# A change to a kernel

A Trainium2 kernel in Tile. Each change is traced through the code before it is run; then its result is given, and at the end why.

## The inputs

From the reference program:

~~~python
kernel_name = 'mk_sandwich_d2_jaxref_r8_966fe1'
~~~

The reference program's inputs, by name, type and shape:

~~~text
L0_attn_hidden_states: float32 [2, 512, 512]
L0_attn_W_in: float32 [2048, 512]
L0_attn_conv_w: float32 [1024, 4]
L0_attn_conv_b: float32 [1024]
L0_attn_W_x: float32 [64, 1024]
L0_attn_W_dt: float32 [1024, 32]
L0_attn_b_dt: float32 [1024]
L0_attn_A_log: float32 [1024, 16]
L0_attn_D: float32 [1024]
L0_attn_W_out: float32 [512, 1024]
L0_ffn_gate_qweight: int32 [64, 1376]
L0_ffn_gate_scales: float16 [4, 1376]
L0_ffn_gate_zeros: int32 [4, 172]
L0_ffn_up_qweight: int32 [64, 1376]
L0_ffn_up_scales: float16 [4, 1376]
L0_ffn_up_zeros: int32 [4, 172]
L0_ffn_down_qweight: int32 [172, 512]
L0_ffn_down_scales: float16 [11, 512]
L0_ffn_down_zeros: int32 [11, 64]
L1_attn_Wq: float32 [512, 16, 32]
L1_attn_bq: float32 [16, 32]
L1_attn_Wk: float32 [512, 16, 1]
L1_attn_bk: float32 [16, 1]
L1_attn_Wv: float32 [512, 16, 1]
L1_attn_bv: float32 [16, 1]
L1_ffn_gate_w: float32 [512, 8]
L1_ffn_up_w: float32 [512, 1024]
L1_ffn_down_w: float32 [1024, 512]
L1_ffn_fc1_w: float32 [512, 256]
L1_ffn_fc2_w: float32 [256, 512]
L1_ffn_expert_w: float32 [256, 256]
L1_ffn_ln_gamma: float32 [512]
L1_ffn_ln_beta: float32 [512]
~~~

## The kernel

This version passes the check below. Parts that the changes do not touch are left out, as marked.

~~~python
from contextlib import ExitStack
import concourse.bass as bass
import concourse.tile as tile
from concourse import mybir
from concourse.bass import ts
from concourse.masks import make_identity
from concourse._compat import with_exitstack
F32 = mybir.dt.float32
F16 = mybir.dt.float16
I32 = mybir.dt.int32
AF = mybir.ActivationFunctionType
ALU = mybir.AluOpType
AX = mybir.AxisListType
PSUM = bass.MemoryType.PSUM
DRAM = bass.MemoryType.DRAM
P = 128
B = 2
S = 512
H = 512
NT = B * S // P
TB = S // P
KH = H // P
D_IN = 1024
NCH = D_IN // P
N_ST = 16
R_DT = 32
R_B, R_C = 32, 48
N_ROW = R_C + N_ST
KCONV = 4
NG = 2
NGI = N_ST // NG
INTER = 1376
PACK = 8
IC = [min(P, INTER - i * P) for i in range((INTER + P - 1) // P)]
HD = 16
NH = 32
INT, LAT, NE = 1024, 256, 8
PW = 2 * P
NP = (INTER + PW - 1) // PW
CUTS = [(0, 2), (2, 4), (4, NP)]
# ... lines 41 to 46 left out
):
    nc = tc.nc
    def pool(scope, name, bufs=1, space=None):
        kw = {"space": space} if space is not None else {"reuse_waits": "tile"}
        return scope.enter_context(tc.tile_pool(name=name, bufs=bufs, **kw))
    const = pool(ctx, "const")
# ... lines 53 to 55 left out
    wst = pool(ctx, "wst", 3)
    x = []
    for t in range(NT):
        xt = xpool.tile([P, H], F32, tag=f"x{t}", name=f"x{t}")
        x.append(xt)
    def load_x(b):
        for t in range(b * TB, (b + 1) * TB):
            (nc.scalar if t % 2 and not b else nc.sync).dma_start(out=x[t], in_=x_in[ts(t, P), :])
    load_x(0)
    ident = const.tile([P, P], F32, name="ident")
    make_identity(nc, ident)
    mhalf = const.tile([P, TB], F32, name="mhalf")
    nc.gpsimd.memset(mhalf, -0.5)
    half = const.tile([P, TB], F32, name="half")
    nc.gpsimd.memset(half, 0.5)
    mhalf3 = const.tile([P, TB, 3], F32, name="mhalf3")
    nc.gpsimd.memset(mhalf3, -0.5)
    NCP = KCONV + 2 + N_ST
    ch = const.tile([P, NCH, NCP], F32, name="ch")
    nc.gpsimd.dma_start(out=ch, in_=chan)
    wdt = const.tile([R_DT + 1, D_IN], F32, name="wdt")
    nc.gpsimd.dma_start(out=wdt, in_=W_dt)
    A = const.tile([P, NCH, N_ST], F32, name="A")
    w48 = const.tile([P, KH, 3 * HD], F32, name="w48")
    b48 = const.tile([P, 3 * HD], F32, name="b48")
    wgt = const.tile([P, KH, NE], F32, name="wgt")
    issued = []
    def w4(src, name, chunks=KH, cols=PW):
        t_ = wst.tile([P, KH, PW], F32, tag="w4", name=name)
        issued.append(nc.sync.dma_start(out=t_[:, :chunks, :cols], in_=src))
        return t_
    def moments(srcs, name):
        mv = stat.tile([P, TB, 2], F32, tag="mv", name=f"mv_{name}")
        for i, s in enumerate(srcs):
            st = stat.tile([P, 6], F32, tag="st", name=f"st_{name}_{i}")
            nc.vector.bn_stats(st, s)
            nc.vector.bn_aggr(mv[:, i, :], st)
        return mv
    def rstd(mv, name, n=TB):
        ve = stat.tile([P, TB], F32, tag="ve", name=f"ve_{name}")
        nc.vector.tensor_scalar(ve[:, :n], mv[:, :n, 1], 1e-5, None, ALU.add)
        rs = stat.tile([P, TB], F32, tag="rs", name=f"rs_{name}")
        nc.gpsimd.tensor_tensor(rs[:, :n], ve[:, :n], mhalf[:, :n], ALU.pow)
        return rs
    def minus_mean(mv, rs, name, n=TB, beside_scan=False):
        if beside_scan:
            nm = stat.tile([P, TB], F32, tag="nm", name=f"nm_{name}")
# ... lines 103 to 108 left out
        nm = stat.tile([P, TB], F32, tag="nm", name=f"nm_{name}")
# ... lines 110 to 113 left out
    def scale_bias(mv, name, n=TB):
        rs = rstd(mv, name, n)
        return rs, minus_mean(mv, rs, name, n)
    def apply(dst, src, rs, nm, i):
        nc.scalar.activation(
            dst, src, AF.Identity, bias=nm[:, i : i + 1], scale=rs[:, i : i + 1]
        )
    def xs(b):
        return x[b * TB : (b + 1) * TB]
# ... lines 123 to 136 left out
    def normed_T(b, dst, bank, xnew, name, **kw):
        norm_tiles(b, range(TB), dst, bank, xnew, name, **kw)
    scans, now = [], [0]
    pool_at = [-9]
    def pool_turn():
        while pool_at[0] == (now[0] - 1) // 2:
            yield 1
        pool_at[0] = (now[0] - 1) // 2
    wgu_d = dram.tile([P, 2, KH, INTER], F32, tag="wgu", name="wgu_d")
    wd_d = dram.tile([INTER, H], F32, tag="wd", name="wd_d")
    wfe_d = dram.tile([P, KH, LAT], F32, tag="wfe", name="wfe_d")
    def zeros(dz, zrs, ng, n, name):
        nw, m = n // PACK, ng * len(zrs)
        zw = dz.tile([P, nw], I32, tag="zw", name=f"zw_{name}")
        for i, zr in enumerate(zrs):
            nc.sync.dma_start(out=zw[i * ng : (i + 1) * ng], in_=zr)
        zi = dz.tile([P, nw, PACK], I32, tag="zi", name=f"zi_{name}")
# ... lines 154 to 157 left out
        zf = dz.tile([P, n], F16, tag="zf", name=f"zf_{name}")
        nc.vector.tensor_scalar(zf[:m], zi[:m].rearrange("p w e -> p (w e)"), 1.0, None, ALU.add)
        zd = dram.tile([m, n], F16, tag=f"zd_{name}", name=f"zd_{name}")
        nc.sync.dma_start(out=zd, in_=zf[:m])
        return [zd[i * ng : (i + 1) * ng] for i in range(len(zrs))]
    RG = P // PACK
    CW = CUTS[0][1] * PW
    def word_loads(parts, n0, n1, qw, z, s, step, eng, engz):
        def at(p0, m):
            return slice(p0, p0 + step * (m - 1) + 1, step)
        n = n1 - n0
        for p0, src, r0, r1, sc, zd in parts:
            eng.dma_start(out=qw[at(p0, r1 - r0), :n], in_=src[r0:r1, n0:n1])
        for rows_, dst, en in ((4, s, eng), (5, z, engz)):
            for part in parts:
                p0, r0, r1, rows = part[0], part[2], part[3], part[rows_]
                g0, g1 = r0 // RG, r1 // RG
                for ga, gb, m in ((g0, g1, RG), (g1, g1 + 1, r1 - g1 * RG)):
                    if m:
                        q0 = p0 + step * (ga * RG - r0)
                        en.dma_start(
                            out=dst[at(q0, (gb - ga) * m), :n],
                            in_=rows[ga:gb, n0:n1].unsqueeze(1).to_broadcast([gb - ga, m, n]),
                        )
    def nibble(q, qw, j):
        nc.vector.tensor_scalar(q, qw, 4 * j, 15, ALU.logical_shift_right, ALU.bitwise_and)
    class GateUpWords:
        def parts(self, zds):
            hp_ = KH * RG
            return [(0, gate_q, 0, hp_, gate_s, zds[0]), (1, up_q, 0, hp_, up_s, zds[1])]
        def cut(self, a, tiles, zds, eng, engz):
            n0, n1 = CUTS[a][0] * PW, min(CUTS[a][1] * PW, INTER)
            qw, z, s, q, w = tiles
            word_loads(self.parts(zds), n0, n1, qw, z, s, 2, eng, engz)
            return [(n0, n1, qw, z, s, q, w, j) for j in range(PACK)]
        def start(self, dq, zds, apart):
            def tl(dt, tag, bufs):
                return lambda name: dq.tile([P, CW], dt, tag=tag, name=f"{tag}_{name}", bufs=bufs)
            self.todo = []
            for a in range(2):
                nm = f"gu{a}"
                self.todo += self.cut(
                    a,
                    (tl(I32, "qw", 2)(nm), tl(F16, "z", 2)(nm), tl(F16, "s", 2)(nm),
                     tl(I32, "q", 4), lambda n: apart(n) or tl(F32, "w", 4)(n)),
                    zds, nc.gpsimd, nc.sync,
                )
        def last(self, tile_of, zds):
            assert not self.todo
            zs = tile_of(F16, 1, "zs_gu2", 2 * S)
            self.todo = self.cut(
                2,
                (tile_of(I32, 0, "qw_gu2"), zs[:, :S], zs[:, S:],
                 lambda n: tile_of(I32, 2 + int(n[-1]) % 2, f"q_{n}"),
                 lambda n: tile_of(F32, 4 + int(n[-1]) % 4, f"w_{n}")),
                zds, nc.sync, nc.sync,
            )
        def steps(self, eng=nc.vector):
            n0, n1, qw, z, s, q_, w_, j = self.todo.pop(0)
            n, nm = n1 - n0, f"gu{n0}_{j}"
            q = q_(nm)
            beside = bool(scans)
            if beside:
                eng = nc.gpsimd
            while beside and (now[0] % 2 == 0 or pool_at[0] == (now[0] - 1) // 2 - 1):
                yield 1
            nibble(q[:, :n], qw[:, :n], j)
            yield 2
            w = w_(nm)
            if eng is nc.vector:
                eng.tensor_sub(w[:, :n], q[:, :n], z[:, :n])
                yield 2
            else:
                nc.scalar.copy(w[:, :n], q[:, :n])
                yield 2
                if beside:
                    yield from pool_turn()
                eng.tensor_sub(w[:, :n], w[:, :n], z[:, :n])
                yield 1
                if beside:
                    yield from pool_turn()
            nc.gpsimd.tensor_mul(w[:, :n], w[:, :n], s[:, :n])
            if beside:
                yield 2
            hp_ = KH * RG
            rows = slice(j % 2 * hp_, (j % 2 + 1) * hp_)
            (nc.sync if beside else nc.gpsimd).dma_start(
                out=wgu_d[rows, :, j // 2, n0:n1].rearrange("r a n -> (r a) n"), in_=w[:, :n]
            )
            yield 2
        def word(self, eng=nc.vector):
            for _ in self.steps(eng):
                pass
    def once(dq):
        def tl(dt, tag, name, bufs=1):
            return dq.tile([P, CW], dt, tag=tag, name=name, bufs=bufs)
        def words(parts, n, name):
            qw, z, s = tl(I32, "qw", f"qw_{name}"), tl(F16, "z", f"z_{name}"), tl(F16, "s", f"s_{name}")
            word_loads(parts, 0, n, qw, z, s, 1, nc.sync, nc.sync)
            r = sum(part[3] - part[2] for part in parts)
            for j in range(PACK):
                q = tl(I32, "q", f"q_{name}_{j}", 2)
                nibble(q[:r, :n], qw[:r, :n], j)
                w = tl(F32, "w", f"w_{name}_{j}", 3)
                nc.vector.tensor_sub(w[:r, :n], q[:r, :n], z[:r, :n])
                nc.gpsimd.tensor_mul(w[:r, :n], w[:r, :n], s[:r, :n])
                yield j, w
        zdd = zeros(dq, [down_z], len(IC), H, "d")[0]
        nr = INTER // PACK
        wd_v = wd_d.rearrange("(r e) n -> e r n", e=PACK)
        for j, w in words([(0, down_q, 0, P, down_s, zdd)], H, "d0"):
            nc.sync.dma_start(out=wd_v[j, :P, :], in_=w[:, :H])
            yield
        m, hw = nr - P, H // 2
        parts = [
            (a * m, down_q[:, ts(a, hw)], P, nr, down_s[:, ts(a, hw)], zdd[:, ts(a, hw)])
            for a in range(2)
        ]
        for j, w in words(parts, hw, "d1"):
            for a in range(2):
                nc.sync.dma_start(out=wd_v[j, P:nr, ts(a, hw)], in_=w[a * m : (a + 1) * m, :hw])
            yield
        nc.sync.dma_start(out=w48[:, :, HD : 2 * HD], in_=Wk.rearrange("(k p) d -> p k d", p=P))
        nc.sync.dma_start(out=w48[:, :, 2 * HD :], in_=Wv.rearrange("(k p) d -> p k d", p=P))
        nc.sync.dma_start(out=b48[:, HD : 2 * HD], in_=bk.partition_broadcast(P))
        nc.sync.dma_start(out=b48[:, 2 * HD :], in_=bv.partition_broadcast(P))
        nc.sync.dma_start(out=wgt, in_=gate_w.rearrange("(k p) e -> p k e", p=P))
        wqs = [(w48[:, k, 0:HD], Wq[ts(k, P)]) for k in range(KH)]
        wqs.append((b48[:, 0:HD], bq.partition_broadcast(P)))
        for i, (dst, src) in enumerate(wqs):
            wq = tl(F32, "w", f"wq{i}", 3)[:, : HD * NH].rearrange("p (d h) -> p d h", h=NH)
            nc.sync.dma_start(out=wq, in_=src)
            nc.vector.tensor_reduce(dst, wq, AX.X, ALU.add)
            yield
    hTs, o16 = {}, {}
    def gu_weights(b, j):
        cols = slice(j * PW, min((j + 1) * PW, INTER))
        n = cols.stop - cols.start
        return [w4(wgu_d[:, a, :, cols], f"w{nm}{b}_{j}", KH, n) for a, nm in enumerate("gu")]
    def gu_proj(ps, w, e, m, hT):
        for kc in range(KH):
            nc.tensor.matmul(
                ps[:m], w[:, kc, e * P : e * P + m], hT[:, kc, :],
                start=(kc == 0), stop=(kc == KH - 1),
            )
        return ps
    def gptq_norm(b):
        mv = moments(o16[b], f"fo{b}")
        mv16 = stat.tile([P, TB, 2], F16, tag="mv16", name=f"mv16_{b}")
        nc.vector.tensor_copy(mv16, mv)
        ve = stat.tile([P, TB], F16, tag="ve16", name=f"ve16_{b}")
        nc.vector.tensor_scalar(ve, mv16[:, :, 1], 1.0013580322265625e-05, None, ALU.add)
        sd16 = stat.tile([P, TB], F16, tag="sd16", name=f"sd16_{b}")
        nc.gpsimd.tensor_tensor(sd16, ve, half, ALU.pow)
        rs = stat.tile([P, TB], F32, tag="rs", name=f"rs16_{b}")
# ... lines 313 to 318 left out
    def xT_tile(name):
        return xTp.tile([P, KH, S], F32, tag="xT", name=name)
    ORDERED = (
# ... lines 322 to 324 left out
    def pin():
        seen = nc.cur_bb.bb.instructions
        for ins in seen[behind.get("n", 0) :]:
            if ins.engine not in ORDERED:
                continue
            prev = behind.get(ins.engine)
            if prev is not None:
                tc.add_manual_dep(
# ... lines 333 to 336 left out
            behind[ins.engine] = ins
        behind["n"] = len(seen)
    def unpinned():
        behind.clear()
        behind["n"] = len(nc.cur_bb.bb.instructions)
    with ExitStack() as mamba:
        up_ = pool(mamba, "mu", 11)
        g0p = pool(mamba, "mg0", NCH)
        smp = pool(mamba, "msm")
        bcp = pool(mamba, "bc")
        jp = pool(mamba, "jp", 3)
        dtp = pool(mamba, "dtp", 2)
        dgp = pool(mamba, "dgp", 2)
        ps_m = pool(mamba, "pm", 2, PSUM)
        def new_u(name):
            return up_.tile([P, S], F32, tag="u", name=name)
        def new_g0(name):
            return g0p.tile([P, S], F32, tag="g0", name=name)
        def jrow(name):
            return jp.tile([P, S], F32, tag="j", name=name)
        def trow(name):
            return jp.tile([P, S], F32, tag="t", name=name, bufs=2)
        def mbank(name):
            return ps_m.tile([P, S], F32, tag="m", name=name)
        u = [[None] * NCH for _ in range(B)]
        g = [[None] * NCH for _ in range(B)]
        dtT, scr, xT = [], [], []
        for b in range(B):
            t_ = smp.tile([R_DT + 1, S], F32, tag=f"dtT{b}", name=f"dtT{b}")
            nc.gpsimd.memset(t_[R_DT : R_DT + 1, :], 1.0)
            dtT.append(t_)
        wx = smp.tile([P, NCH, N_ROW], F32, name="wx")
        nc.gpsimd.dma_start(out=wx, in_=W_x)
        pick = trow("pick")[:, : NG * P].rearrange("p (n q) -> p n q", n=NG)
        for n in range(NG):
            nc.gpsimd.tensor_copy(pick[:, n, :], ident[:, R_B + n : R_B + n + 1].to_broadcast([P, P]))
        Bbs = [[None] * NGI for _ in range(B)]
        Cbs = [[None] * NGI for _ in range(B)]
        st = {}
        def w_in(part, b, c):
            key = "w", part, b, c // 2
            if key not in st:
                st[key] = w4(W_in[part * NCH // 2 + c // 2], f"w_{'xg'[part]}{b}_{c // 2}")
            return st[key]
        def evict_x(c, ps, uc):
            nc.scalar.activation(
                uc, ps, AF.Identity,
                bias=ch[:, c, KCONV : KCONV + 1], scale=ch[:, c, KCONV - 1 : KCONV],
            )
        def conv(c, ps, uc):
            for s in range(1, KCONV):
                nc.vector.scalar_tensor_tensor(
                    uc[:, s:], ps[:, : S - s], ch[:, c, KCONV - 1 - s : KCONV - s],
                    uc[:, s:], ALU.mult, ALU.add,
                )
        def diag(k):
            c = k % NCH
            t_ = dgp.tile([P, P], F32, tag="dg", name=f"dg{k}")
            nc.scalar.activation(t_, ident, AF.Copy, scale=ch[:, c, KCONV + 1 : KCONV + 2])
            st["diag", k] = t_
        def ranks_of(b, c, i, ps):
            nc.tensor.matmul(
                ps[:, i, :], u[b][c][:, ts(i, P)], wx[:, c, :],
                start=(c == 0), stop=(c == NCH - 1),
            )
        def ranks_norm(b, ps):
            sq = jrow(f"sq{b}")[:, : TB * N_ROW].rearrange("p (i r n) -> p i r n", i=TB, n=N_ST)
            nc.scalar.activation(sq.rearrange("p i r n -> p i (r n)"), ps, AF.Square)
            yield 2
            ss = stat.tile([P, TB, 3], F32, tag="ss", name=f"ss{b}")
# ... lines 407 to 410 left out
            r = stat.tile([P, TB, 3], F32, tag="rr", name=f"rr{b}")
            eng = nc.gpsimd if b else nc.vector
            eng.tensor_scalar(r[:, :, 0], ss[:, :, 0], 1.0 / R_DT, 1e-6, ALU.mult, ALU.add)
            eng.tensor_scalar(r[:, :, 1:], ss[:, :, 1:], 1.0 / N_ST, 1e-6, ALU.mult, ALU.add)
            yield 1
            if b:
                nc.gpsimd.tensor_tensor(r, r, mhalf3, ALU.pow)
            else:
                nc.scalar.activation(r, r, AF.Sqrt)
                nc.vector.reciprocal(r, r)
            yield 3
            nb = jrow(f"nb{b}")[:, : TB * N_ROW].rearrange("p (i r) -> p i r", i=TB)
            eng = nc.gpsimd if b else nc.vector
            eng.tensor_mul(
                nb[:, :, :R_DT], ps[:, :, :R_DT], r[:, :, 0:1].to_broadcast([P, TB, R_DT])
# ... lines 426 to 432 left out
        def ranks_rows(b, pt):
            for i in range(TB):
                nc.tensor.transpose(pt[:N_ROW, ts(i, P)], st["nb", b][:, i, :], ident)
            return pt
        def ranks_out(b, pt):
            bc = st["bc"] = jrow(f"bc{b}")
            nc.scalar.copy(dtT[b][:R_DT, :], pt[:R_DT])
            if b:
                nc.scalar.copy(bc[R_B:N_ROW], pt[R_B:N_ROW])
            else:
                nc.vector.tensor_copy(bc[R_B:N_ROW], pt[R_B:N_ROW])
            sc = dram.tile([N_ROW - R_B, S], F32, tag=f"scr{b}", name=f"scr{b}")
            nc.sync.dma_start(out=sc, in_=bc[R_B:N_ROW])
            scr.append(sc)
        def states(b, gi, which="BC"):
            for lst, lo, nm in ((Bbs[b], 0, "B"), (Cbs[b], R_C - R_B, "C")):
                if nm not in which:
                    continue
                t_ = bcp.tile([P, NG, S], F32, tag=f"{nm}{gi}", name=f"{nm}{b}_{gi}")
                n0 = lo + gi * NG
                ins = nc.sync.dma_start(
                    out=t_, in_=scr[b][n0 : n0 + NG, :].partition_broadcast(P)
                )
                lst[gi] = t_
            return ins
        def dt_in(b, c, ps=None):
            ps = ps or mbank(f"pv{b}_{c}")
            nc.tensor.matmul(ps, wdt[:, ts(c, P)], dtT[b], start=True, stop=True)
            return ps
        def dt_out(b, c, ps):
            dt = dtp.tile([P, S], F32, tag="dt", name=f"dt{b}_{c}")
            nc.scalar.activation(dt, ps, AF.Softplus)
            st["dt", b, c] = dt
        gw = GateUpWords()
        with ExitStack() as p1:
            dq = pool(p1, "dq", 1)
            dz = pool(p1, "dz", 1)
            ps_1 = pool(p1, "p1mm", 2, PSUM)
            ps_r = pool(p1, "p1r", 1, PSUM)
            def bank1(i, name):
                return mbank(name) if i % 2 else ps_1.tile([P, S], F32, tag="mm", name=name)
            xT.append(xT_tile("xT0"))
            mvs, rn, xns, tps = {}, {}, {}, {}
            for i in range(TB + 2):
# ... lines 477 to 480 left out
                if 0 <= i - 1 < TB:
                    j = i - 1
                    rs = rn[j]
                    nm = minus_mean(mvs[j], rs, f"m0_{j}", 1)
                    xn = jrow(f"xn0_{j}")
                    apply(xn, x[j], rs, nm, 0)
                    tp = tps[j] = bank1(j, f"tp0_{j}").rearrange("p (k t) -> p k t", k=KH)
                    for kc in range(KH):
                        nc.tensor.transpose(tp[:, kc, :], xn[:, ts(kc, P)], ident)
                if 0 <= i - 2 < TB:
                    nc.scalar.copy(xT[0][:, :, ts(i - 2, P)], tps[i - 2])
            nc.scalar.activation(A, ch[:, :, KCONV + 2 :], AF.Exp)
            zds = zeros(dz, [gate_z, up_z], KH, INTER, "gu")
            apart = [f"gu{CUTS[1][0] * PW}_{j}" for j in range(PACK - 4, PACK)]
            gw.start(dq, zds, lambda n: new_g0(f"w_{n}") if n in apart else None)
            nc.vector.tensor_scalar(A, A, -1.0, None, ALU.mult)
            diag(0)
            pr = ps_r.tile([P, TB, S], F32, tag="psm", name="psm0")[:, :, :N_ROW]
            for c in range(NCH):
                w = w_in(0, 0, c)
                ps = bank1(c, f"px0_{c}")
                for k in range(KH):
# ... lines 503 to 505 left out
                    if k == 1 and c >= 2:
                        for i in range(TB):
                            ranks_of(0, c - 2, i, pr)
                uc = u[0][c] = new_u(f"u0_{c}")
                evict_x(c, ps, uc)
                early = [gw.steps() for _ in range(4 if c == 0 else 0)]
                for word in early:
                    next(word)
                for word in early[:2]:
                    next(word)
                conv(c, ps, uc)
                nc.scalar.activation(uc, uc, AF.Silu)
                for word in early:
                    for _ in word:
# ... lines 520 to 524 left out
            for i in range(TB):
                ranks_of(0, NCH - 2, i, pr)
            pg = mbank("pg0_0")
            for k in range(KH):
# ... lines 529 to 531 left out
            for i in range(TB):
                ranks_of(0, NCH - 1, i, pr)
            g[0][0] = new_g0("g0_0")
            nc.scalar.activation(g[0][0], pg, AF.Silu)
            root = stat.tile([P, 1], F32, tag="root", name="root", bufs=1)
# ... lines 537 to 549 left out
                    states(0, gi + 1, "B")
                if gi:
                    states(0, gi - 1, "C")
            states(0, NGI - 1, "C")
            last = states(0, 0, "B")
            gw.word()
            dt_out(0, 0, dt_in(0, 0, bank1(0, "pv0_0")))
            pin()
        g1p = pool(mamba, "mg1", 1)
        def g1_tile(dt, i, name, cols=S):
            return g1p.tile([P, cols], dt, tag=f"g1{i}", name=name)
        with ExitStack() as p2:
            bxp = pool(p2, "bx", 6)
            ps_y = pool(p2, "p2y", 1, PSUM)
            ps_du = pool(p2, "p2du", 1, PSUM)
            ps_da1 = pool(p2, "p2da1", 1, PSUM)
            ps_da0 = pool(p2, "p2da0", 1, PSUM)
            das = []
            for i, ps_da in enumerate((ps_da0, ps_da1)):
                da = ps_da.tile([P, NG, S], F32, tag=f"da{i}", name=f"da{i}")
                das.append(da)
            B0 = das[1]
            for n in range(NG):
                nc.tensor.matmul(
                    B0[:, n, :], pick[R_B : R_B + N_ST, n, :], st["bc"][R_B : R_B + N_ST],
# ... lines 575 to 578 left out
            scans.append(1)
            def spawn(gen, lag=0):
                jobs.append([now[0] + lag, gen])
            def tick():
                now[0] += 1
                for job in list(jobs):
                    if job[0] <= now[0]:
                        try:
                            job[0] = now[0] + next(job[1])
                        except StopIteration:
                            jobs.remove(job)
            def silu_of(dst, src, th, rows=P):
                nc.scalar.activation(th[:rows], src[:rows], AF.Tanh, scale=0.5)
                nc.scalar.mul(dst[:rows], src[:rows], 0.5)
                nc.scalar.activation(th[:rows], th[:rows], AF.Identity, bias=1.0)
                yield 2
                yield from pool_turn()
                nc.gpsimd.tensor_mul(dst[:rows], th[:rows], dst[:rows])
            turns = []
            def bank_free():
                return len(turns) < 2 or turns[-2][1] is not None
            def release(name):
                next(t for t in turns if t[0] == name)[1] = now[0]
            def bank(name):
                while not bank_free():
                    yield None
                turns.append([name, None])
                return mbank(name)
            MM = 0.86
            STEP = 3.5
            def in_proj(b, ps, w, e, k0=0):
                for k in range(k0, KH):
                    nc.tensor.matmul(
                        ps, w[:, k, ts(e, P)], xT[b][:, k, :], start=(k == 0), stop=(k == KH - 1)
                    )
                    yield MM
            def gate_job(b, c, ps):
                gc = g[b][c] = new_g0(f"g0_{c}") if b == 0 else g1_tile(F32, c, f"g1_{c}")
                release(f"pg{b}_{c}")
                yield from silu_of(gc, ps, trow(f"th{b}_{c}"))
            def gate(b, c):
                w = w_in(1, b, c)
                if c + 2 - c % 2 < NCH:
                    w_in(1, b, c + 2 - c % 2)
                if (b, c) == (0, 1):
                    turns.append([f"pg{b}_{c}", None])
                    ps = first_gate
                    yield from in_proj(b, ps, w, c % 2, KH - 1)
                else:
                    ps = yield from bank(f"pg{b}_{c}")
                    yield from in_proj(b, ps, w, c % 2)
                spawn(gate_job(b, c, ps), 2)
            def x_job(c, ps):
                uc = u[1][c] = new_u(f"u1_{c}")
                evict_x(c, ps, uc)
                yield 2
                conv(c, ps, uc)
                release(f"px1_{c}")
                yield 2
                th = trow(f"tu1_{c}")
                nc.scalar.activation(th, uc, AF.Tanh, scale=0.5)
                nc.scalar.activation(th, th, AF.Identity, bias=half[:, 0:1], scale=0.5)
                yield 2
                yield from pool_turn()
                nc.gpsimd.tensor_mul(uc, th, uc)
                st["u1", c] = now[0]
            def proj_x(c):
                w = w_in(0, 1, c)
                if c + 2 - c % 2 < NCH:
                    w_in(0, 1, c + 2 - c % 2)
                while now[0] < 2 * (NGI * (c - 3) + 4):
                    yield None
                ps = yield from bank(f"px1_{c}")
                yield from in_proj(1, ps, w, c % 2)
                spawn(x_job(c, ps), 2)
            def until(key, lag):
                while st.get(key, 1 << 30) + lag > now[0]:
                    yield None
            def norm_job(b, name):
                mv = stat.tile([P, TB, 2], F32, tag="mv", name=f"mv_{name}")
                for i, src in enumerate(xs(b)):
                    xn = jrow(f"xj_{name}_{i}")
                    nc.scalar.activation(
                        xn, src, AF.Identity, scale=-1.0 / H, accum_out=mv[:, i, 0:1]
                    )
                    yield 2
                    nc.scalar.activation(
                        xn, src, AF.Square, bias=mv[:, i, 0:1], accum_out=mv[:, i, 1:2]
                    )
                    yield 2
                yield from pool_turn()
                ve = stat.tile([P, TB], F32, tag="ve", name=f"ve_{name}")
                nc.gpsimd.tensor_scalar(ve, mv[:, :, 1], 1.0 / H, 1e-5, ALU.mult, ALU.add)
                rs = stat.tile([P, TB], F32, tag="rs", name=f"rs_{name}")
                nc.gpsimd.tensor_tensor(rs, ve, mhalf, ALU.pow)
                nm = stat.tile([P, TB], F32, tag="nm", name=f"nm_{name}")
                nc.gpsimd.tensor_mul(nm, mv[:, :, 0], rs)
                yield 3
                for i in range(TB):
                    yield 2
                    while i >= 2 and (name, i - 2, "free") not in st:
                        yield 1
                    xn = jrow(f"xn_{name}_{i}")
                    apply(xn, xs(b)[i], rs, nm, i)
                    st[name, i] = now[0]
                    st[name, i, "xn"] = xn
            def turned(name, dst):
                for i in range(TB):
                    lag = 1 if name == "f0" and i >= TB - 2 else 2
                    yield from until((name, i), lag)
                    tp = yield from bank(f"tp_{name}_{i}")
# ... lines 690 to 692 left out
                    def out(i=i, tp=tp):
                        nc.scalar.copy(dst[:, :, ts(i, P)], tp)
                        release(f"tp_{name}_{i}")
                        st[name, i, "free"] = st[name, "out"] = now[0]
                        yield 1
# ... lines 698 to 702 left out
            def ranks1_job(pm):
                sb = jrow("pr1")[:, : TB * N_ROW].rearrange("p (i r) -> p i r", i=TB)
                nc.scalar.copy(sb, pm)
                release("psm1")
                yield 2
                yield from ranks_norm(1, sb)
                st["nb1"] = now[0]
            def ranks1():
                yield from until(("u1", NCH - 1), 3)
                pm = yield from bank("psm1")
                pm = pm[:, : TB * N_ROW].rearrange("p (i r) -> p i r", i=TB)
                for i in range(TB):
                    for c in range(NCH):
                        ranks_of(1, c, i, pm)
                        if c % 4 == 3:
                            yield MM
                spawn(ranks1_job(pm), 2)
            def rows1():
                yield from until("nb1", 1)
                pt = yield from bank("pt1")
                ranks_rows(1, pt)
                def out():
                    ranks_out(1, pt)
                    release("pt1")
                    st["rows1"] = now[0]
                    yield 1
                spawn(out(), 2)
                yield MM / 2
            def spread_out(b, i, name, rs, nm):
                xn = jrow(f"xn_{name}_{i}")
                apply(
                    xn.rearrange("p (k a r) -> p r k a", k=KH, a=2),
                    xs(b)[i].rearrange("p (r k a) -> p r k a", k=KH, a=2), rs, nm, 0,
                )
                st[name, i] = now[0]
                st[name, i, "xn"] = xn
            def norm_one(b, i, name):
                mv = moments([xs(b)[i]], f"{name}_{i}")
                rs = rstd(mv, f"{name}_{i}", 1)
                nm = minus_mean(mv, rs, f"{name}_{i}", 1, True)
                yield 4
                spread_out(b, i, name, rs, nm)
            def add_normed(b, i, src, o):
                name = f"mo{b}_{i}"
                mv = moments([src], name)
                yield 1
                rs = rstd(mv, name, 1)
                nm = minus_mean(mv, rs, name, 1, True)
                yield 4
                apply(o, src, rs, nm, 0)
                yield 2
                nc.gpsimd.tensor_add(xs(b)[i], xs(b)[i], o)
                yield 1
            w_out = W_outT.rearrange("(j k p) h -> j p k h", p=P, k=2)
            def wo_pair(b, i, j):
                w = wst.tile([P, 2, H], F32, tag="w4", name=f"wo{b}_{i}_{j}")
                nc.sync.dma_start(out=w, in_=w_out[j])
                return w
            def late_tile(i, ps, o):
# ... lines 762 to 765 left out
                apply(o, ps, rs, nm, 0)
                release(f"po0_{i}")
                yield 1
                nc.vector.tensor_add(xs(0)[i], xs(0)[i], o)
# ... lines 770 to 774 left out
            def out_job(i, ps):
                o = jrow(f"o0_{i}")
                if i >= TB - 2:
                    yield from late_tile(i, ps, o)
                    return
                nc.scalar.copy(o, ps)
                release(f"po0_{i}")
                yield 3
                yield from add_normed(0, i, o, o)
                yield 1
                yield from norm_one(0, i, "f0")
            def fc1_expert():
                fT = w4(fc1_wT.rearrange("p k (a n) -> p (k a) n", n=PW), "wf1T")
                fT = fT.rearrange("p (k a) n -> p k (a n)", k=LAT // P)
                ex = w4(expert_w, "wex", LAT // P, LAT)
                for a in range(KH // 2):
                    ps = yield from bank(f"pfe{a}")
                    for e in range(2):
                        for k in range(LAT // P):
                            nc.tensor.matmul(
                                ps[:, ts(e, LAT)], fT[:, k, ts(2 * a + e, P)], ex[:, k, :],
                                start=(k == 0), stop=(k == LAT // P - 1),
                            )
                        yield MM
                    def out(a=a, ps=ps):
                        t_ = trow(f"fe{a}")
                        nc.scalar.copy(t_, ps)
                        release(f"pfe{a}")
                        nc.sync.dma_start(
                            out=wfe_d[:, 2 * a : 2 * a + 2, :].rearrange("p k n -> p (k n)"), in_=t_
                        )
                        yield 1
                    spawn(out(), 2)
            def out_tiles():
                yield from until("fin7", 0)
                todo = [(i, j) for i in range(TB) for j in range(NCH // 2)]
                ws = {}
                for n, (i, j) in enumerate(todo):
                    for m in range(n, min(n + 2, len(todo))):
                        if m not in ws:
                            ws[m] = wo_pair(0, *todo[m])
                    if j == 0:
                        ps = yield from bank(f"po0_{i}")
                    for e in range(2):
                        c = 2 * j + e
                        nc.tensor.matmul(
                            ps, g[0][c][:, ts(i, P)], ws[n][:, e, :],
                            start=(c == 0), stop=(c == NCH - 1),
                        )
                        yield MM
                    if j == NCH // 2 - 1:
                        spawn(out_job(i, ps), 2)
            its = {}
            def ffn_gate_job(i, ps):
                it = its[i] = (new_g0 if i < NCH else new_u)(f"it0_{i}")
                release(f"fg0_{i}")
                yield from silu_of(it, ps, trow(f"ti0_{i}"), IC[i])
                st["it", i] = now[0]
            def ffn_up_job(i, ps):
                while ("it", i) not in st or now[0] < st["it", i] + 2:
                    yield 1
                nc.vector.tensor_mul(its[i][: IC[i]], its[i][: IC[i]], ps[: IC[i]])
                release(f"fu0_{i}")
            def ffn0():
                hT = hTs["f", 0]
                wt = {0: gu_weights(0, 0)}
                for i, m in enumerate(IC):
                    j, e = divmod(i, 2)
                    for a, job in enumerate((ffn_gate_job, ffn_up_job)):
                        ps = yield from bank(f"f{'gu'[a]}0_{i}")
                        for kc in range(KH):
# ... lines 846 to 849 left out
                            yield MM
                        spawn(job(i, ps), 2)
                    if not e and j + 1 < NP:
                        wt[j + 1] = gu_weights(0, j + 1)
            def stream():
                for c in range(1, NCH):
                    yield from gate(0, c)
                xT.append(xT_tile("xT1"))
                w_in(0, 1, 0)
                yield from turned("n1", xT[1])
                for c in range(NCH):
                    yield from proj_x(c)
                yield from until("words", 2)
# ... lines 863 to 867 left out
                yield from rows1()
                for c in range(NCH - 4, NCH):
                    yield from gate(1, c)
                yield from fc1_expert()
# ... lines 872 to 875 left out
            def words_job():
                with tc.issue_after(last.ins):
                    gw.last(g1_tile, zds)
                yield 8
                running = []
                for _ in range(len(gw.todo)):
                    yield 6
                    running.append(gw.steps())
                    spawn(running[-1])
                while any(word.gi_frame is not None for word in running):
                    yield 1
                st["words"] = now[0]
            order = [(b, c) for b in range(B) for c in range(NCH)]
            NS = len(order) * NGI
            bxs = {}
            def exps(s):
                k, gi = divmod(s, NGI)
                b, c = order[k]
                for i in range(NG):
                    n = gi * NG + i
                    nc.scalar.activation(
                        das[s % 2][:, i, 1:], st["dt", b, c][:, 1:], AF.Exp, scale=A[:, c, n : n + 1]
                    )
            def new_du(k):
                b, c = order[k]
                du = st["du"] = ps_du.tile([P, S], F32, tag="du", name=f"du{b}_{c}")
                nc.scalar.copy(du, st["dt", b, c])
            def times_B(s):
                k, gi = divmod(s, NGI)
                b, c = order[k]
                if gi == 0:
                    nc.vector.tensor_mul(st["du"], u[b][c], st["du"])
                bx = bxs[s] = bxp.tile([P, NG, S], F32, tag="bx", name=f"bx{b}_{c}_{gi}")
                nc.vector.tensor_mul(bx, st["du"].unsqueeze(1).to_broadcast([P, NG, S]), Bbs[b][gi])
            def scan(s):
                flat = bxs[s].rearrange("p n t -> p (n t)")
                nc.vector.tensor_tensor_scan(
                    flat, das[s % 2].rearrange("p n t -> p (n t)"), flat, 0.0, ALU.mult, ALU.add
                )
            def times_C(s):
                b, c = order[s // NGI]
                nc.gpsimd.tensor_mul(bxs[s], bxs[s], Cbs[b][s % NGI])
                if paired(s):
                    nc.gpsimd.tensor_add(bxs[s][:, 0, :], bxs[s][:, 0, :], bxs[s][:, 1, :])
            def paired(s):
                k, gi = divmod(s, NGI)
                return order[k][0] == 1 and (k - NCH not in (2, 3) and gi in (1, 5) or k - NCH < 2 and gi % 2 == 1)
            def sums(s):
                k, gi = divmod(s, NGI)
                b, c = order[k]
                ns = 1 if paired(s) else NG
                cost = ns * MM
                if gi == 0:
                    y = st["y"] = ps_y.tile([P, S], F32, tag="y", name=f"py{b}_{c}")
                    nc.tensor.matmul(y, st["diag", k], u[b][c], start=True, stop=False)
                    cost += MM
                bx = bxs.pop(s)
                for i in range(ns):
                    last = gi == NGI - 1 and i == ns - 1
                    nc.tensor.matmul(st["y"], ident, bx[:, i, :], start=False, stop=last)
                return cost
            def fin(k):
                b, c = order[k]
                y = jrow(f"y{b}_{c}")
                nc.scalar.copy(y, st["y"])
                def times_gate():
                    yield from pool_turn()
                    nc.gpsimd.tensor_mul(g[b][c], g[b][c], y)
                    st[f"fin{k}"] = now[0]
                spawn(times_gate(), 1)
            def dt_job(k, ps):
                dt_out(*order[k], ps)
                release(f"pv{k}")
                yield 1
            pe = stream()
            spawn(words_job(), 4)
            spawn(norm_job(1, "n1"), 2)
            d0 = jrow("d0")
            nc.vector.tensor_mul(d0, u[0][0], st["dt", 0, 0])
            st["du"] = ps_du.tile([P, S], F32, tag="du", name="du0_0")
            exps(0)
            bxs[0] = bxp.tile([P, NG, S], F32, tag="bx", name="bx0_0_0")
            nc.vector.tensor_mul(bxs[0], d0.unsqueeze(1).to_broadcast([P, NG, S]), B0)
            nc.scalar.copy(st["du"], d0)
            nc.vector.memset(das[1][:, :, 0:1], 0.0)
            exps(1)
            free, dt_due = 0.0, None
            for s in range(NS + 3):
                k, gi = divmod(s, NGI)
                free = min(free, MM) + STEP
                if gi == 1 and k + 1 < len(order):
                    dt_due = k + 1
                if gi == 2 and k:
                    fin(k - 1)
                for part in ((1, 0) if gi == 2 or 2 <= s < NS + 2 and paired(s - 2) else (0, 1)):
                    if part == 0:
                        if 0 <= s - 2 < NS:
                            free -= sums(s - 2)
                    else:
                        while free > 0 and s < NS:
                            if dt_due and bank_free():
                                turns.append([f"pv{dt_due}", None])
                                spawn(dt_job(dt_due, dt_in(*order[dt_due])), 2)
                                free -= MM
                                dt_due = None
# ... lines 981 to 984 left out
                tick()
                if gi == 4 and k + 1 < len(order):
                    diag(k + 1)
                if 0 < s < NS - 1:
                    times_B(s + 1)
                    if gi == NGI - 2 and k + 1 < len(order):
                        new_du(k + 1)
                tick()
                if s < NS:
# ... lines 994 to 998 left out
                    times_C(s)
                    if order[k] == (0, NCH - 1):
                        states(1, gi)
                pin()
# ... lines 1003 to 1006 left out
        with ExitStack() as p3:
# ... lines 1008 to 1010 left out
            def obank(name):
                return ps_o.tile([P, H], F32, tag="o", name=name)
# ... lines 1013 to 1031 left out
            for i, m in enumerate(IC):
                j, e = divmod(i, 2)
                if not e:
                    w = wst.tile([P, 2, H], F32, tag="w4", name=f"wd0_{j}")
# ... lines 1036 to 1049 left out
            for t in range(TB):
                o = o16p.tile([P, H], F16, tag="o16", name=f"o16_0_{t}")
# ... lines 1052 to 1061 left out
    def bank(name):
        return ps_mm.tile([P, S], F32, tag="mm", name=name)
    def tbank(name):
        return ps_tp.tile([P, S], F32, tag="tp", name=name)
    def nrow(name):
        return lp.tile([P, S], F32, tag="xn", name=name)
    def obank(name):
        return ps_o.tile([P, H], F32, tag="o", name=name)
    def row(name):
        return act.tile([P, S], F32, tag="a", name=name)
    wdn = []
    w2p = pool(ctx, "w2", 4)
    def w2(src, name, rows=P):
        t_ = w2p.tile([P, H], F32, tag="w2", name=name)
        nc.sync.dma_start(out=t_[:rows], in_=src)
        return t_
    gam = wdp.tile([P, H], F32, name="gam")
    bet = wdp.tile([P, H], F32, name="bet")
    def layer_T(b, name, **kw):
        hTs[name, b] = hp.tile([P, KH, S], F32, tag="hT", name=f"hT_{name}{b}")
        normed_T(b, hTs[name, b], tbank, nrow, f"{name}{b}", **kw)
    def gptq(b):
# ... lines 1084 to 1086 left out
        def down(i):
            m = IC[i]
            w = w2(wd_d[i * P : i * P + m, :], f"wd{b}_{i}", m)
            for t in range(TB):
                nc.tensor.matmul(
                    fo[t], its[i][:m, ts(t, P)], w[:m],
                    start=(i == 0), stop=(i == len(IC) - 1),
                )
# ... lines 1095 to 1108 left out
        for t in range(TB):
            o = lp.tile([P, H], F16, tag=f"o16_{t}", name=f"o16_{b}_{t}")
            nc.scalar.copy(o, fo[t])
            o16[b].append(o)
    def attention(b):
        layer_T(b, "a")
        h = hTs["a", b]
        ps = tbank(f"pqkv{b}").rearrange("p (i r) -> p i r", i=TB)[:, :, : 3 * HD]
# ... lines 1117 to 1122 left out
        qkv = lp.tile([P, TB, 3 * HD], F32, tag="qkv", name=f"qkv{b}")
        nc.vector.tensor_add(qkv, ps, b48.unsqueeze(1).to_broadcast([P, TB, 3 * HD]))
        full = [P, TB, HD, HD]
        sc = lp.tile(full, F32, tag="sc", name=f"sc{b}")
# ... lines 1127 to 1131 left out
        mx = lp.tile([P, TB, HD], F32, tag="mx", name=f"mx{b}")
        nc.vector.tensor_reduce(mx, sc, AX.X, ALU.max)
        nc.vector.tensor_sub(sc, sc, mx.unsqueeze(3).to_broadcast(full))
        nc.scalar.activation(sc, sc, AF.Exp, scale=HD**-0.5)
        den = lp.tile([P, TB, HD], F32, tag="den", name=f"den{b}")
# ... lines 1137 to 1139 left out
        o = lp.tile([P, TB, HD], F32, tag="ao", name=f"ao{b}")
# ... lines 1141 to 1148 left out
    def latent(b):
        h = hTs["l", b]
        ps = tbank(f"plg{b}").rearrange("p (i r) -> p i r", i=TB)[:, :, :NE]
# ... lines 1152 to 1157 left out
        lg = lp.tile([P, TB, NE], F32, tag="lg", name=f"lgt{b}")
        nc.scalar.copy(lg, ps)
        top = lp.tile([P, TB, 8], F32, tag="top", name=f"top{b}")
        for i in range(TB):
            nc.vector.max(top[:, i, :], lg[:, i, :])
        rw = lp.tile([P, TB, 1], F32, tag="rw", name=f"rw{b}")
        nc.vector.tensor_add(rw, top[:, :, 0:1], top[:, :, 1:2])
        def proj(w, src, e, name):
            ps = bank(name)
            for kc in range(KH):
                nc.tensor.matmul(
                    ps, w[:, kc, ts(e, P)], src[kc], start=(kc == 0), stop=(kc == KH - 1)
                )
            return ps
# ... lines 1172 to 1185 left out
        if not wdn:
            for kc in range(INT // P):
                t_ = wdp.tile([P, H], F32, tag=f"wdn{kc}", name=f"wdn{kc}")
# ... lines 1189 to 1203 left out
        def last(i, o, pd):
            def normed(nm_):
                mv = moments([o], nm_)
                rs = rstd(mv, nm_, 1)
                apply(o, o, rs, minus_mean(mv, rs, nm_, 1, True), 0)
            nc.vector.tensor_add(o, o, pd)
            normed(f"lo{b}_{i}")
            yield
            nc.vector.tensor_mul(o, o, gam)
            nc.vector.tensor_add(o, o, bet)
            normed(f"lx{b}_{i}")
            yield
            nc.vector.tensor_add(xs(b)[i], xs(b)[i], o)
            t = b * TB + i
            nc.sync.dma_start(out=out[ts(t, P), :], in_=x[t])
            yield
# ... lines 1220 to 1241 left out
def kernel(**inputs):
# ... lines 1243 to 1247 left out
    def per_channel(v):
        return v.reshape(NCH, P, -1).transpose(1, 0, 2)
    def rows(w):
        return w.reshape(-1, P, w.shape[1]).transpose(1, 0, 2)
    def columns(w):
        return w.reshape(-1, P, w.shape[1] // PW, PW).transpose(2, 1, 0, 3)
# ... lines 1254 to 1276 left out
    for name, v in given.items():
        v = np.ascontiguousarray(v)
        arrays[f"in_{name}"] = v
        args.append(
            nc.dram_tensor(f"in_{name}", v.shape, mybir.dt.from_np(v.dtype), kind="ExternalInput").ap()
        )
    args.append(nc.dram_tensor("out_0", (B * S, H), F32, kind="ExternalOutput").ap())
# ... lines 1284 to 1288 left out
~~~

## The check

Each version is built for the chip and then run in the instruction-level simulator with its race detector on. The run must end, and the outputs must be finite and agree with the reference within bounds. A version can fail by a data race, a semaphore race, a deadlock, NaN or inf, wrong values, a read of memory that it has not written, or a refusal by the build. The simulator fills memory that was never written with NaN and refuses most reads of bytes that still belong to an earlier tile. Tile gives a tile its slot at its first write; tiles of one tag take their slots in the order in which the code first writes them, while other ready work may be reordered; a deadlock over slots is found when the kernel is built.

## Change 1, to the kernel above

~~~diff
--- before.py
+++ after.py
@@ -199,7 +199,7 @@
                 self.todo += self.cut(
                     a,
                     (tl(I32, "qw", 2)(nm), tl(F16, "z", 2)(nm), tl(F16, "s", 2)(nm),
-                     tl(I32, "q", 4), lambda n: apart(n) or tl(F32, "w", 4)(n)),
+                     tl(I32, "q", 4), lambda n: apart(n) or tl(F32, "w", 3)(n)),
                     zds, nc.gpsimd, nc.sync,
                 )
         def last(self, tile_of, zds):
@@ -256,9 +256,9 @@
             word_loads(parts, 0, n, qw, z, s, 1, nc.sync, nc.sync)
             r = sum(part[3] - part[2] for part in parts)
             for j in range(PACK):
-                q = tl(I32, "q", f"q_{name}_{j}", 2)
+                q = tl(I32, "q", f"q_{name}_{j}", 1)
                 nibble(q[:r, :n], qw[:r, :n], j)
-                w = tl(F32, "w", f"w_{name}_{j}", 3)
+                w = tl(F32, "w", f"w_{name}_{j}", 1)
                 nc.vector.tensor_sub(w[:r, :n], q[:r, :n], z[:r, :n])
                 nc.gpsimd.tensor_mul(w[:r, :n], w[:r, :n], s[:r, :n])
                 yield j, w
@@ -285,7 +285,7 @@
         wqs = [(w48[:, k, 0:HD], Wq[ts(k, P)]) for k in range(KH)]
         wqs.append((b48[:, 0:HD], bq.partition_broadcast(P)))
         for i, (dst, src) in enumerate(wqs):
-            wq = tl(F32, "w", f"wq{i}", 3)[:, : HD * NH].rearrange("p (d h) -> p d h", h=NH)
+            wq = tl(F32, "w", f"wq{i}", 1)[:, : HD * NH].rearrange("p (d h) -> p d h", h=NH)
             nc.sync.dma_start(out=wq, in_=src)
             nc.vector.tensor_reduce(dst, wq, AX.X, ALU.add)
             yield
@@ -346,6 +346,7 @@
         bcp = pool(mamba, "bc")
         jp = pool(mamba, "jp", 3)
         dtp = pool(mamba, "dtp", 2)
+        spt = pool(mamba, "spt", 1)
         dgp = pool(mamba, "dgp", 2)
         ps_m = pool(mamba, "pm", 2, PSUM)
         def new_u(name):
@@ -383,8 +384,11 @@
                 uc, ps, AF.Identity,
                 bias=ch[:, c, KCONV : KCONV + 1], scale=ch[:, c, KCONV - 1 : KCONV],
             )
-        def conv(c, ps, uc):
-            for s in range(1, KCONV):
+        def tap(c, ps, t_):
+            s = KCONV - 1
+            nc.scalar.activation(t_[:, s:], ps[:, : S - s], AF.Copy, scale=ch[:, c, 0:1])
+        def conv(c, ps, uc, taps=KCONV):
+            for s in range(1, taps):
                 nc.vector.scalar_tensor_tensor(
                     uc[:, s:], ps[:, : S - s], ch[:, c, KCONV - 1 - s : KCONV - s],
                     uc[:, s:], ALU.mult, ALU.add,
@@ -461,7 +465,16 @@
             return ps
         def dt_out(b, c, ps):
             dt = dtp.tile([P, S], F32, tag="dt", name=f"dt{b}_{c}")
-            nc.scalar.activation(dt, ps, AF.Softplus)
+            ex = [spt.tile([P, S], F32, tag=f"z{i}", name=f"z{i}_{b}_{c}") for i in range(4)]
+            nc.scalar.activation(ex[0], ps, AF.Abs)
+            nc.scalar.activation(ex[1], ps, AF.Relu)
+            nc.scalar.activation(ex[0], ex[0], AF.Exp, scale=-1.0)
+            nc.scalar.activation(ex[2], ex[0], AF.Identity, bias=1.0)
+            nc.scalar.activation(ex[3], ex[2], AF.Ln)
+            nc.scalar.activation(ex[2], ex[2], AF.Identity, bias=1.0, scale=-1.0)
+            nc.gpsimd.tensor_add(ex[0], ex[0], ex[2])
+            nc.gpsimd.tensor_add(ex[0], ex[0], ex[3])
+            nc.gpsimd.tensor_add(dt, ex[0], ex[1])
             st["dt", b, c] = dt
         gw = GateUpWords()
         with ExitStack() as p1:
@@ -559,7 +572,7 @@
         def g1_tile(dt, i, name, cols=S):
             return g1p.tile([P, cols], dt, tag=f"g1{i}", name=name)
         with ExitStack() as p2:
-            bxp = pool(p2, "bx", 6)
+            bxp = pool(p2, "bx", 4)
             ps_y = pool(p2, "p2y", 1, PSUM)
             ps_du = pool(p2, "p2du", 1, PSUM)
             ps_da1 = pool(p2, "p2da1", 1, PSUM)
@@ -631,11 +644,20 @@
             def x_job(c, ps):
                 uc = u[1][c] = new_u(f"u1_{c}")
                 evict_x(c, ps, uc)
+                th = trow(f"tu1_{c}")
+                if c < NCH - 2:
+                    yield 1
+                    tap(c, ps, th)
+                    yield 1
+                    conv(c, ps, uc, KCONV - 1)
+                    release(f"px1_{c}")
+                    yield from pool_turn()
+                    nc.gpsimd.tensor_add(uc[:, KCONV - 1 :], uc[:, KCONV - 1 :], th[:, KCONV - 1 :])
+                else:
+                    yield 2
+                    conv(c, ps, uc)
+                    release(f"px1_{c}")
                 yield 2
-                conv(c, ps, uc)
-                release(f"px1_{c}")
-                yield 2
-                th = trow(f"tu1_{c}")
                 nc.scalar.activation(th, uc, AF.Tanh, scale=0.5)
                 nc.scalar.activation(th, th, AF.Identity, bias=half[:, 0:1], scale=0.5)
                 yield 2
@@ -806,13 +828,12 @@
                         yield 1
                     spawn(out(), 2)
             def out_tiles():
+                todo = [(i, j) for i in range(TB) for j in range(NCH // 2)]
+                ws = {n: wo_pair(0, *todo[n]) for n in range(2)}
                 yield from until("fin7", 0)
-                todo = [(i, j) for i in range(TB) for j in range(NCH // 2)]
-                ws = {}
                 for n, (i, j) in enumerate(todo):
-                    for m in range(n, min(n + 2, len(todo))):
-                        if m not in ws:
-                            ws[m] = wo_pair(0, *todo[m])
+                    if n + 2 < len(todo):
+                        ws[n + 2] = wo_pair(0, *todo[n + 2])
                     if j == 0:
                         ps = yield from bank(f"po0_{i}")
                     for e in range(2):
~~~

### Trace

1. Hunks, in order.
- `GateUpWords.start`: SBUF tag `w` goes from 4 to 3 buffers.
- `once.words`: `q` 2 to 1, `w` 3 to 1. The `wq` tiles also go to 1.
- New pool `spt`, one buffer, opened under `mamba`.
- New `tap`; `conv` gains `taps`.
- `dt_out`: one Softplus becomes six ACT and three Pool instructions over tags `z0`..`z3`.
- `bxp`: 6 to 4 buffers of [128, 2, 512] F32.
- `x_job`: for `c < 6`, the last tap goes to ACT into the `t` row, and Pool adds it.
- `out_tiles`: two `wo_pair` loads precede `until("fin7", 0)`, then the prefetch distance is two.

2. `w` with 3 buffers. Could the four `early` words need four slots? Outside the scan `beside` is false. The first `next` on each emits only `nibble`, so four `q` tiles live, and `q` keeps 4. `for word in early[:2]: next(word)` writes two `w` tiles. The final loop finishes word 0 (sub already done, then multiply and store), then word 1, then writes word 2's `w`, then word 3's. Word 3 takes word 0's slot, whose store is already emitted. At most three live; closed by `for _ in word:`.

3. `once` with one `q` and one `w`. Trip j=0: nibble, `tensor_sub`, `tensor_mul`, then the consumer's `nc.sync.dma_start(out=wd_v[j, :P, :], in_=w[:, :H])`. Trip j=1: nibble needs `q` free, whose last reader is the earlier subtraction; the subtraction needs `w` free, whose last reader is that store. In d1 two stores follow each `w`, both before the next resume. For `wq`, each load after the first waits for the preceding `tensor_reduce`, already emitted. All nine trips keep this order. It is slower, without a cycle in the printed lines. The pool passed to `once` is left out.

4. Space. Each `z` tag takes 512·4 = 2048 bytes, so `spt` adds 8 KiB. In p2, `bx` gives back 2·4 KiB = 8 KiB, an exact balance. In p1, `w` gives back 2 KiB and `once` 2+4 = 6 KiB, if its pool counts there. p3 lies under `mamba` and gains 8 KiB; its pools are left out. The total cannot be formed.

5. `dt_out` values. `ex[0]` = |v|, `ex[1]` = relu(v), `ex[0]` = z = exp(-|v|), `ex[2]` = w = 1+z rounded, `ex[3]` = ln w, `ex[2]` = 1-w. The sum is z+(1-w)+ln w+relu(v). This is softplus with the rounding of 1+z restored. For v=0: z=1, w=2, 1+(-1)+0.693+0 = 0.693, right. For large |v|: w=1, z+0+0+relu(v), right. The argument of Ln lies in [1, 2], so no NaN arises.

6. `dt_out` legality. ACT reads `ps` from PSUM; Pool reads only `ex` tiles and writes `dt`, all SBUF. The Trainium skill's PSUM page bars GpSimd from PSUM, and no Pool operand is there. `AF.Identity, bias=1.0` already stands in `silu_of`. Every `z` tile is fully written before it is read, and all its accesses lie inside one call, so one buffer cannot leave a later user behind the next call's first write. `exps` and `new_du` now depend on Pool, but on instructions emitted earlier.

7. `bx` with 4. At iteration s, `sums(s - 2)` pops and reads tile s-2, in either part order; `times_B(s + 1)` comes after it. At s=5, tile 6 takes tile 2's slot, read by `sums(2)` at iteration 4. Live tiles are 4, 5, 6. At the end, `times_B` stops at s+1 = NS-1. No later reader of a reused slot exists; three live of four.

8. `tap` arithmetic. With `KCONV` = 4, s=3: `t_[:, 3:]` = `ps[:, :509]`·`ch[:, c, 0:1]`, the omitted coefficient `KCONV - 1 - s` = 0. `conv(c, ps, uc, KCONV - 1)` runs s=1, 2. Pool adds `th[:, 3:]` to `uc[:, 3:]`, both SBUF. Columns 0..2 of `th` are not read before Tanh writes the full row. `AF.Copy` with a column scale is the form in `diag`. `release` follows both readers of `ps`, and the ACT/DVE accesses to one bank are ordered by the framework.

9. `t` has 2 buffers: can the longer-lived `th` deadlock? A third `tap` emitted ahead of the first row's Tanh would make ACT wait for its own later instruction. For a job starting at tick T: evict at T, tap T+1, conv T+2, add T+2+w1, Tanh T+4+w1, multiply T+6+w1+w2, the w's being waits in `pool_turn`. A projection is four matmuls at 0.86; each step leaves about 3.5-1.72 less occasional extras, so jobs start some 4.4 ticks apart. The tap of c+2 comes near T+9.8. Tanh falls behind it only if w1 exceeds about 5.

10. How large can the waits be? Each step of two ticks grants one turn. x_jobs ask for about 0.9 per step, words for two per six ticks, `fin` for one per eight steps. Overlap with the words lasts only their last few. A word also holds back while `pool_at[0] == (now[0] - 1) // 2 - 1`, so it yields to a busy Pool. `tick` serves `jobs` oldest first, so job c precedes c+1 and c+2. A backlog of one or two turns gives waits of two to four ticks each. A multiply slightly behind the third tap makes ACT wait for Pool; that closes a cycle only if Pool first needs an exp issued after the tap. `exps` run ahead of `times_C`, leaving some ticks. The margin is thin, and the exact ticks depend on `norm_job` and on left-out parts of `turned`; no cycle is shown.

11. Delayed words: word j+2 shares `q` with word j through `2 + int(n[-1]) % 2`. Three held words passing the nibble condition in one tick would be dangerous. They are spawned six ticks apart. The first of them finds an idle step. The two others differ in parity, so they do not share a `q` tile.

12. `out_tiles`. Tag `w4` has 3 buffers. Before `fin7`, tiles 0 and 1 load; their slots' former users have matmuls already emitted. At n=0 tile 2 loads: 0, 1, 2 live. At n=1, tile 3 takes tile 0's slot, after n=0's matmuls. At n=14 and n=15 nothing loads, as `n + 2 < len(todo)` fails. `ws[n]` exists on all 16 trips. The source is an input, ready from the start. While the generator waits, the single PE stream allocates no other `w4` tile.

13. Weighing. Values, legality, initialisation and rotations close. The riskiest new access is `tap`'s early write of the two-buffer `t` row; `while pool_at[0] == (now[0] - 1) // 2` with oldest-first service keeps the backlog short. What remains is that margin and the p3 space. The forecast is that the version passes, with deadlock the main alternative.

Verdict before the run: it passes the check (chance of passing: 63 in 100).

### Result

The version deadlocked.

~~~text
DeadlockException: Deadlock detected!
Tile w_g1_1_1440 (needed by I-1441, InstDMACopy from kernel.py::85) is waiting for a slot of tag 'w4' of pool 'wst' (bufs=3); all of that tag's slots are held by w_g1_0_1438, w_x1_2_1045, w_x1_3_1144.
Tile tu1_3_1156 (needed by I-1166, InstActivation from kernel.py::389) is waiting for a slot of tag 't' of pool 'jp' (bufs=2); all of that tag's slots are held by tu1_1_1056, tu1_2_1093.
If the tiles on a line above must be live at the same time, raise bufs= for their tag or give some of them another tag.
  line 1305, in kernel: with tile.TileContext(nc) as tc:
~~~

## Trying a fix

Step 9 found this fault: I-1166 is the `tap` of tu1_3, the third row for `t`'s two buffers, held by tu1_1 and tu1_2. Step 10's margin fails. Likely w_g1_1, short of a `w4` slot, only waits behind that stall. A row needs its predecessor's multiply issued.

~~~diff
--- before.py
+++ after.py
@@ -646,5 +646,7 @@
                 evict_x(c, ps, uc)
                 th = trow(f"tu1_{c}")
-                if c < NCH - 2:
+                def row_free():
+                    return c < 2 or ("u1", c - 2) in st
+                if c < NCH - 2 and row_free():
                     yield 1
                     tap(c, ps, th)
@@ -659,4 +661,6 @@
                     release(f"px1_{c}")
                 yield 2
+                while not row_free():
+                    yield 1
                 nc.scalar.activation(th, uc, AF.Tanh, scale=0.5)
                 nc.scalar.activation(th, th, AF.Identity, bias=half[:, 0:1], scale=0.5)
~~~

Job c now first writes its row only after job c-2's multiply is issued, so each parity of c holds at most one of the two slots. A crowded job runs all taps on the vector engine and releases its bank without waiting for a Pool turn. No space is added. A later Tanh could still delay batch 1's ranks, and the left-out pools or a hidden second deadlock could fail the build. A pass is more likely than not. Chance of passing: 70 in 100.

The patched version passed the check.

The run confirms that ordering the row behind the multiply two jobs back is enough; not which stall closed the cycle, and nothing was run on a chip. The patch cures the fault, giving up the ACT tap wherever that row is held; how many jobs keep it is not shown. "predecessor's multiply" should name job `c - 2`, and "all taps" excludes `evict_x`'s, on ACT. `gate_job`'s rows share tag `t` without this guard.

## Why change 1 failed

The rule that decides comes from the stated check: a slot is taken at the first write, and the next tile gets it only after the old tile's last user. An engine held in order at that write must therefore have no work behind it that this user still needs, directly or through other queues. Which queues `pin` holds in order stands in `ORDERED`, whose lines are left out. Before the change, `th` was first written at Tanh, with one `pool_turn` in its life. Which ACT work the late multiply needed is not shown.

On a chip. The build stops while the instructions are being ordered, so no program exists and nothing reaches a chip.

The trace in hindsight. Steps 9 and 10 reached the right place and dismissed it. Step 9 tested whether "Tanh falls behind it only if w1 exceeds about 5", but the slot is freed by the multiply, at T+6+w1+w2 on its own figures. With the tap two jobs later near T+9.8, w1+w2 above 3.8 puts that multiply behind the tap, and step 10 granted "waits of two to four ticks each", a sum of 4 to 8.

Step 10 then relied on `exps` running ahead. Any ACT result issued after the tap that Pool needs first closes the cycle, not only "an exp", and this same change gives `dt_out` six activations and three `nc.gpsimd.tensor_add`, which take no `pool_turn` and tie Pool to ACT. Step 6's "instructions emitted earlier" says nothing about a blocked ACT queue. Step 13's "rotations close" was false for tag `t`, and its remaining margin should have carried the forecast to a deadlock. Apart from the fault, step 3's "All nine trips" is a miscount: the `wq` loop makes `KH` + 1 = 5 trips, and each loop over `words` makes eight.

To carry over. When a change moves a rotating tile's first write earlier, recount its life from that write to its last reader, every Pool-turn wait included, against the spacing of the jobs that share the tag. If job c+bufs can write before that reader is issued, look for a path from the reader back to work that the blocked engine holds behind that write.
